# Residual loads and attention-sum stores (the `xr` ring and `x1` traffic) issued from the GpSimd queue instead of the Sync queue

A Trainium2 kernel in raw Bass, reviewed for correctness before it was run.

## The reference

~~~python
import numpy as np
import jax
import jax.numpy as jnp
def _softmax(x, axis=-1):
    return jax.nn.softmax(x, axis=axis)
def _gelu(x):
    return jax.nn.gelu(x, approximate=True)
def _silu(x):
    return jax.nn.silu(x)
def _sigmoid(x):
    return jax.nn.sigmoid(x)
def _layernorm(x, axis=-1, eps=1e-05):
    m = jnp.mean(x, axis=axis, keepdims=True)
    v = jnp.var(x, axis=axis, keepdims=True)
    return (x - m) / jnp.sqrt(v + eps)
def _scatter_add(tgt, idx, src, axis=0):
    return tgt.at[idx].add(src)
def _segment_sum(src, seg, n):
    return jax.ops.segment_sum(src, seg, n)
kernel_name = 'mk_decoder_preln_d1_seqx_r4_574ece'
def setup_inputs(seed: int=0):
    np.random.seed(seed)
    _w = jnp.asarray
    def _rec_inputs():
        import jax
        import jax.numpy as jnp
        _rk = jax.random.key(seed)
        x = 7.22e-05 + 1 * jax.random.normal(jax.random.fold_in(_rk, 1), (32, 100, 512), jnp.float32)
        _lenS = 100 - jax.random.randint(jax.random.fold_in(_rk, 7), (32,), 0, max(1, 100 // 4) + 1, jnp.int32)
        _lenS2 = 361 - jax.random.randint(jax.random.fold_in(_rk, 8), (32,), 0, max(1, 361 // 4) + 1, jnp.int32)
        _ctx_512P = jax.random.normal(jax.random.fold_in(_rk, 11), (32, 16, 128), jnp.float32)
        _ctx_512c = jax.random.dirichlet(jax.random.fold_in(_rk, 511), 0.3 * jnp.ones((16,), jnp.float32), (32, 361))
        _ctx_512t = jnp.einsum('bsk,bkd->bsd', _ctx_512c, _ctx_512P)
        _ctx_512t = _ctx_512t * jax.lax.rsqrt(jnp.mean(jnp.square(_ctx_512t)) + 1e-12) * 0.953939
        ctx_512 = -0.000514642 + 1.00011 * (_ctx_512t + 0.3 * jax.random.normal(jax.random.fold_in(_rk, 611), (32, 361, 128), jnp.float32))
        return (x, ctx_512)
    x, ctx_512 = _rec_inputs()
    def _L0_attn_setup():
        import jax, jax.numpy as jnp
        import numpy as np
        EPS = 1e-06
        def rms_norm(x, scale):
            x32 = x.astype(jnp.float32)
            mean2 = jnp.mean(jnp.square(x32), axis=-1, keepdims=True)
            return x32 * jax.lax.rsqrt(mean2 + EPS) * scale
        key = jax.random.key(seed)
        ks = jax.random.split(key, 7)
        B, S, E, H, D = (2, 512, 512, 16, 128)
        w_std = 1.0 / np.sqrt(E)
        x = jax.random.normal(ks[0], (B, S, E), jnp.float32)
        wq = jax.random.normal(ks[1], (E, H, D), jnp.float32) * w_std
        wk = jax.random.normal(ks[2], (E, H, D), jnp.float32) * w_std
        wv = jax.random.normal(ks[3], (E, H, D), jnp.float32) * w_std
        wo = jax.random.normal(ks[4], (H, D, E), jnp.float32) * (1.0 / np.sqrt(H * D))
        q_scale = jnp.ones((D,), jnp.float32)
        k_scale = jnp.ones((D,), jnp.float32)
        return {'x': x, 'wq': wq, 'wk': wk, 'wv': wv, 'wo': wo, 'q_scale': q_scale, 'k_scale': k_scale}
    _L0_attn_all = _L0_attn_setup()
    _L0_attn_in = {k: v for k, v in _L0_attn_all.items() if k in ('wq', 'wk', 'wv', 'wo', 'q_scale', 'k_scale')}
    del _L0_attn_all
    def _L0_xattn_setup():
        import jax, jax.numpy as jnp
        import numpy as np
        B, S, H, NH, L = (2, 512, 512, 16, 128)
        HD = H // NH
        key = jax.random.key(seed)
        k1, k2, k3, k4, k5 = jax.random.split(key, 5)
        scale = 0.02
        return {'q': jax.random.normal(k1, (B, S, H), dtype=jnp.float32), 'latent_kv': jax.random.normal(k2, (B, S, L), dtype=jnp.float32), 'Wq': jax.random.normal(k3, (H, H), dtype=jnp.float32) * scale, 'Wkv_expand': jax.random.normal(k4, (2 * H, L), dtype=jnp.float32) * scale, 'Wout': jax.random.normal(k5, (H, H), dtype=jnp.float32) * scale}
    _L0_xattn_all = _L0_xattn_setup()
    _L0_xattn_in = {k: v for k, v in _L0_xattn_all.items() if k in ('Wq', 'Wkv_expand', 'Wout')}
    del _L0_xattn_all
    def _L0_ffn_setup():
        import jax, jax.numpy as jnp
        import numpy as np
        B, S, D = (4, 512, 512)
        DFF = 1408
        E, K, R = (8, 2, 16)
        SCALING = 32.0 / 16.0
        key = jax.random.key(seed)
        ks = jax.random.split(key, 12)
        s = lambda k, shape, scale: jax.random.normal(k, shape, dtype=jnp.float32) * scale
        return {'x': s(ks[0], (B, S, D), 1.0), 'Wg': s(ks[1], (DFF, D), 0.02), 'Wu': s(ks[2], (DFF, D), 0.02), 'Wd': s(ks[3], (D, DFF), 0.02), 'Wr': s(ks[4], (E, D), 0.02), 'Ag': s(ks[5], (E, R, D), 0.02), 'Bg': s(ks[6], (E, DFF, R), 0.02), 'Au': s(ks[7], (E, R, D), 0.02), 'Bu': s(ks[8], (E, DFF, R), 0.02), 'Ad': s(ks[9], (E, R, DFF), 0.02), 'Bd': s(ks[10], (E, D, R), 0.02)}
    _L0_ffn_all = _L0_ffn_setup()
    _L0_ffn_in = {k: v for k, v in _L0_ffn_all.items() if k in ('Wg', 'Wu', 'Wd', 'Wr', 'Ag', 'Bg', 'Au', 'Bu', 'Ad', 'Bd')}
    del _L0_ffn_all
    return {'x': x, 'ctx_512': ctx_512, 'L0_attn_wq': _L0_attn_in['wq'], 'L0_attn_wk': _L0_attn_in['wk'], 'L0_attn_wv': _L0_attn_in['wv'], 'L0_attn_wo': _L0_attn_in['wo'], 'L0_attn_q_scale': _L0_attn_in['q_scale'], 'L0_attn_k_scale': _L0_attn_in['k_scale'], 'L0_xattn_Wq': _L0_xattn_in['Wq'], 'L0_xattn_Wkv_expand': _L0_xattn_in['Wkv_expand'], 'L0_xattn_Wout': _L0_xattn_in['Wout'], 'L0_ffn_Wg': _L0_ffn_in['Wg'], 'L0_ffn_Wu': _L0_ffn_in['Wu'], 'L0_ffn_Wd': _L0_ffn_in['Wd'], 'L0_ffn_Wr': _L0_ffn_in['Wr'], 'L0_ffn_Ag': _L0_ffn_in['Ag'], 'L0_ffn_Bg': _L0_ffn_in['Bg'], 'L0_ffn_Au': _L0_ffn_in['Au'], 'L0_ffn_Bu': _L0_ffn_in['Bu'], 'L0_ffn_Ad': _L0_ffn_in['Ad'], 'L0_ffn_Bd': _L0_ffn_in['Bd']}
def reference(x, ctx_512, L0_attn_wq, L0_attn_wk, L0_attn_wv, L0_attn_wo, L0_attn_q_scale, L0_attn_k_scale, L0_xattn_Wq, L0_xattn_Wkv_expand, L0_xattn_Wout, L0_ffn_Wg, L0_ffn_Wu, L0_ffn_Wd, L0_ffn_Wr, L0_ffn_Ag, L0_ffn_Bg, L0_ffn_Au, L0_ffn_Bu, L0_ffn_Ad, L0_ffn_Bd):
    import jax
    import jax.numpy as jnp
    def _L0_attn_ref(x, wq, wk, wv, wo, q_scale, k_scale):
        import jax, jax.numpy as jnp
        import numpy as np
        EPS = 1e-06
        def rms_norm(x, scale):
            x32 = x.astype(jnp.float32)
            mean2 = jnp.mean(jnp.square(x32), axis=-1, keepdims=True)
            return x32 * jax.lax.rsqrt(mean2 + EPS) * scale
        q = jnp.einsum('bse,ehd->bshd', x, wq)
        k = jnp.einsum('bse,ehd->bshd', x, wk)
        v = jnp.einsum('bse,ehd->bshd', x, wv)
        qn = rms_norm(q, q_scale)
        kn = rms_norm(k, k_scale)
        scores = jnp.einsum('bqhd,bkhd->bhqk', qn, kn)
        attn = jax.nn.softmax(scores, axis=-1)
        out = jnp.einsum('bhqk,bkhd->bqhd', attn, v)
        return jnp.einsum('bqhd,hde->bqe', out, wo)
    def _L0_xattn_ref(q, latent_kv, Wq, Wkv_expand, Wout):
        import jax, jax.numpy as jnp
        import numpy as np
        B, S, H, NH, L = (2, 512, 512, 16, 128)
        HD = H // NH
        b, sq, _ = q.shape
        sk = latent_kv.shape[1]
        qp = q @ Wq.T
        kv = latent_kv @ Wkv_expand.T
        k, v = jnp.split(kv, 2, axis=-1)
        qh = qp.reshape(b, sq, NH, HD).transpose(0, 2, 1, 3)
        kh = k.reshape(b, sk, NH, HD).transpose(0, 2, 1, 3)
        vh = v.reshape(b, sk, NH, HD).transpose(0, 2, 1, 3)
        inv_sqrt_d = 1.0 / jnp.sqrt(jnp.float32(HD))
        scores = jnp.einsum('bhqd,bhkd->bhqk', qh, kh) * inv_sqrt_d
        causal = jnp.tril(jnp.ones((sq, sk), dtype=bool))
        scores = jnp.where(causal, scores, jnp.finfo(scores.dtype).min)
        attn = jax.nn.softmax(scores, axis=-1)
        out = jnp.einsum('bhqk,bhkd->bhqd', attn, vh)
        out = out.transpose(0, 2, 1, 3).reshape(b, sq, H)
        return out @ Wout.T
    def _L0_ffn_ref(x, Wg, Wu, Wd, Wr, Ag, Bg, Au, Bu, Ad, Bd):
        import jax, jax.numpy as jnp
        import numpy as np
        B, S, D = (4, 512, 512)
        DFF = 1408
        E, K, R = (8, 2, 16)
        SCALING = 32.0 / 16.0
        b, s, d = x.shape
        xf = x.reshape(-1, d)
        gate_base = xf @ Wg.T
        up_base = xf @ Wu.T
        base_out = jax.nn.silu(gate_base) * up_base @ Wd.T
        router_logits = xf @ Wr.T
        probs = jax.nn.softmax(router_logits.astype(jnp.float32), axis=-1)
        topw, topi = jax.lax.top_k(probs, K)
        topw = topw.astype(x.dtype)
        expert_w = jnp.sum(jax.nn.one_hot(topi, E, dtype=x.dtype) * topw[..., None], axis=1)
        def expert_step(acc, params):
            Ag_e, Bg_e, Au_e, Bu_e, Ad_e, Bd_e, we = params
            g_lora = xf @ Ag_e.T @ Bg_e.T * SCALING
            u_lora = xf @ Au_e.T @ Bu_e.T * SCALING
            h = jax.nn.silu(gate_base + g_lora) * (up_base + u_lora)
            d_delta = h @ Ad_e.T @ Bd_e.T * SCALING
            return (acc + d_delta * we[:, None], None)
        acc0 = jnp.zeros_like(base_out)
        acc, _ = jax.lax.scan(expert_step, acc0, (Ag, Bg, Au, Bu, Ad, Bd, expert_w.T))
        return (base_out + acc).reshape(b, s, d)
    x = x + _L0_attn_ref(_layernorm(x, axis=-1), L0_attn_wq, L0_attn_wk, L0_attn_wv, L0_attn_wo, L0_attn_q_scale, L0_attn_k_scale)
    x = x + _L0_xattn_ref(_layernorm(x, axis=-1), ctx_512, L0_xattn_Wq, L0_xattn_Wkv_expand, L0_xattn_Wout)
    x = x + _L0_ffn_ref(_layernorm(x, axis=-1), L0_ffn_Wg, L0_ffn_Wu, L0_ffn_Wd, L0_ffn_Wr, L0_ffn_Ag, L0_ffn_Bg, L0_ffn_Au, L0_ffn_Bu, L0_ffn_Ad, L0_ffn_Bd)
    return x
_drawn_inputs = setup_inputs
def setup_inputs(seed=0):
    import zlib
    import numpy as np
    out = dict(_drawn_inputs(seed))
    spreads = {'L0_attn_q_scale': (1.0, 0.2), 'L0_attn_k_scale': (1.0, 0.2)}
    factors = {'L0_xattn_Wq': 8.0,
     'L0_ffn_Wr': 8.0,
     'L0_ffn_Ag': 8.0,
     'L0_ffn_Bg': 8.0,
     'L0_ffn_Au': 8.0,
     'L0_ffn_Bu': 8.0,
     'L0_ffn_Ad': 8.0,
     'L0_ffn_Bd': 8.0,
     'L0_ffn_Wd': 55.868}
    for name, (base, spread) in spreads.items():
        noise = np.random.default_rng([zlib.crc32(name.encode()), seed]).standard_normal(out[name].shape)
        drawn = base * np.exp(spread * noise) if base else spread * noise
        out[name] = jnp.asarray(drawn.astype(out[name].dtype))
    for name, factor in factors.items():
        out[name] = (out[name] * factor).astype(out[name].dtype)
    return out
~~~

## The kernel before

This version passed the check below.

Parts that the change does not touch are left out, as marked.

~~~python
from contextlib import ExitStack
import numpy as np
import concourse.bass as bass
from concourse import mybir
ALU = mybir.AluOpType
ACT = mybir.ActivationFunctionType
AX = mybir.AxisListType
F32 = mybir.dt.float32
F16 = mybir.dt.float16
BF16 = mybir.dt.bfloat16
P = 128
S = 100
E = 512
KC = E // P
H = 16
D = 128
HG = 4
NHG = H // HG
GB = 5
TILES = 25
AHEAD = 4
SLOTS = 4
P_SCALE = 1024.0
ROWS = 112
ORING = 512
X_SCALE = 16.0
W_SCALE = 64.0
V_SCALE = 8.0
F = 1408
FC = F // P
NE = 8
R = 16
L = 128
CD = E // H
CV_SCALE = 32.0
H_SCALE = 8.0
LORA = 2.0
MEM = 53208
# ... lines 39 to 49 left out
def valued_at(n):
    return [u for u in range(NHG * TILES) if first_use(u) - 1 == n]
def summed_at(n):
    return [hg * TILES + t for hg in range(NHG) for t in range(TILES)
            if hg * 32 + (t * P + P - 1) // S + 2 == n]
# ... lines 55 to 58 left out
def decoder_layer(nc, x, wq, wk, wv, wo, q_scale, k_scale, ctxT_in, cwq, cwkv_in, cwo, wg, wu, wd,
                  ag, au, ad, bg, bu, bd, wr, x1, out):
    NB = x.shape[0] // S
    FULL, REST = NB // GB, NB % GB
    NT, TM = tiles_of(GB)
    GS = GB * S
    STEPS, ALL = NHG * NB, NHG * TILES
    assert NB * S == TILES * P and NB == 32
    with ExitStack() as ctx:
        def sb(name, shape, dt):
            return ctx.enter_context(nc.sbuf_tensor(name, shape, dt))
        def sem(name):
            return ctx.enter_context(nc.semaphore(name))
# ... lines 72 to 161 left out
        cut = Cut(a_rest)
        xr = cut([3, E])
        probs = cut([HG, S])
        assert cut.at <= hb_at
# ... lines 166 to 194 left out
        ps = ctx.enter_context(nc.psum_tensor("ps", [P, 8, 512], F32))
        ps_v, ps_s, ps_w, ps_o = (ps[:, b, :] for b in range(4, 8))
        names = ("ident0 ident half scales qks wld0 wld1 whi wlo xin0 xin1 xin2 bst mv var rstd xn lnT xhi "
                 "xlo qp kp sqq sqk ss ms rr qf khi klo qhi qlo qkT0 qkT1 vp ve vb0 vb1 s mx exp den rden "
                 "norm phi plo pz pT0 pT1 vlo o ohi olo w xr0 xr1 xr2 add st0 st1 st2")
        s = {n: sem("s_" + n) for n in names.split()}
        names = ("wld0 wld1 whi wlo wkv mask rank y yn_in ctx out bst mv var rstd yn lnT lnhi lnlo "
                 "qp qpe ck cke v ve sc mx sub exp den rden norm pT pTe pv ohi olo w x2 "
                 "rl top rexp chain spread mT mTe a am ahi alo base gb sg0 ub lora gs us sgs "
                 "h hhi hlo ad dt dsum dhi dlo yp add moved")
        c = {n: sem("c_" + n) for n in names.split()}
        block = ctx.enter_context(nc.Block())
        FIRST_STEP = projected_step(0) - 4
# ... lines 208 to 213 left out
        UNITS = []
        for n in range(FIRST_STEP, STEPS):
            UNITS += [("rows", u) for u in turned_tile(n)]
            UNITS += [(m, u) for u in projected_at(n) for m in ("q", "k")]
# ... lines 218 to 225 left out
        def load_step(piece):
            return ((FIRST_STEP, FIRST_STEP, -4, -2)[piece] if piece < 4
                    else max(split_step(piece - 2) + 1, split_step(piece) - 4))
        def pieces_split(n):
# ... lines 230 to 243 left out
        def placed(u):
            return 16 * sum(len(value_runs(k)) for k in range(u % 2, u + 1, 2))
        def stored(w):
            return 16 * (w // 3 + 1)
        B_SPLIT = [98, 100, 102, 104, 106, 108, 110, 112, 114, 116, 118, 124, 126]
        B_ROWS, B_STATS, B_NORM = 111, 120, 122
        def slot_b(n):
            return 1 if n < len(B_SPLIT) else n % 2
        def fills_b(n):
            return sum(slot_b(k) == slot_b(n) for k in range(n + 1))
        def before_b(n):
            return max([k for k in range(n) if slot_b(k) == slot_b(n)], default=-1)
        def b_pieces_split(n):
            return [k for k, at in enumerate(B_SPLIT) if at == n]
        def b_pieces_loaded(n):
            return [k for k, at in enumerate(B_SPLIT) if at - 1 == n]
        def over_groups(eng, group):
            with eng.Fori(0, FULL - 1) as g:
                group(g, GB, GB)
            group(FULL - 1, GB, REST)
            if REST:
                group(FULL, REST, 0)
        LN_STATS_CHUNK, LN_ROWS_CHUNK = FC - 5, FC - 4
        OUT_PIECES = NT * (FC + 1)
        OUT_AT, OUT_AFTER = {}, (6, 6)
        for nb in (GB, REST):
            n = (OUT_PIECES - sum(OUT_AFTER)) // (nb + 1) // 6
            OUT_AT[nb] = [[0, 0, 0, 0, 6 * n]] + [[n, n, n, n, 2 * n]] * (nb - 1) + [[n, n, n, 0, 3 * n]]
            assert sum(map(sum, OUT_AT[nb])) + sum(OUT_AFTER) == OUT_PIECES
        def out_tiles_at(b, nb, last_nb):
            done = [sum(map(sum, OUT_AT[nb][:n])) // (FC + 1) for n in (max(b - 1, 0), b)]
            return range(*done) if last_nb else range(0)
        QP_BANKS = (0, 1, 4, 5)
        def early_tiles(nb):
            nt, tm = tiles_of(nb)
            return [t for t in range(nt) if -(-(t + 1) * tm // S) <= nb - 1]
        w_src = [w.rearrange("(c p) n -> p c n", p=P) for w in (wq, wk, wv)]
        wo_src = wo.rearrange("(h d) n -> d h n", d=D)
        def piece_src(k):
            hg, m = divmod(k, 4)
            return (w_src[m][:, :, hg * 512:(hg + 1) * 512] if m < 3
                    else wo_src[:, hg * HG:(hg + 1) * HG, :])
        def piece(k, hi):
            hg, m = divmod(k, 4)
            qkv_hi, qkv_lo, out_hi, out_lo = w_a[hg % 2]
            if m < 3:
                return (qkv_hi if hi else qkv_lo)[:, :, m, :]
            return (out_hi if hi else out_lo)[:, :, :]
        B_PIECES = []
        def flat(ap):
            return ap if len(ap.shape) == 2 else ap.rearrange("p a b -> p (a b)")
        def add_piece(src, chunks, width, *parts):
            B_PIECES.append((src, chunks, width, parts))
        def add_pieces(hi, lo, src, chunks, width):
            step = max(1, 2048 // width)
            src = src.rearrange("(c p) n -> p c n", p=P)
            for a in range(0, chunks, step):
                b = min(chunks, a + step)
                add_piece(src[:, a:b, :], b - a, width,
                          (flat(hi)[:, a * width:b * width], flat(lo)[:, a * width:b * width],
                           0, (b - a) * width))
        for args in ((cwq_hi, cwq_lo, cwq, KC, E), (cwo_hi, cwo_lo, cwo, KC, E),
                     (wr_hi, wr_lo, wr, KC, NE), (ag_hi, ag_lo, ag, KC, P),
                     (au_hi, au_lo, au, KC, P), (ad_hi, ad_lo, ad, FC, P),
                     (bu_hi, bu_lo, bu, 1, F)):
            add_pieces(*args)
        for hi, lo, w in ((wg_hi, wg_lo, wg), (wu_hi, wu_lo, wu)):
            for e in range(KC):
                add_piece(w.rearrange("(c p) n -> p c n", p=P)[:, e:e + 1, :], 1, F,
                          (hi[e], lo[e], 0, F))
        add_piece(bg.rearrange("(c p) n -> p c n", p=P), 1, F,
                  (xT_hi[:, 0:3, 2 * F:], xT_lo[:, 0:3, 2 * F:], 0, 9 * P),
                  (xT_hi[:, 3, 2 * F:2 * F + 2 * P], xT_lo[:, 3, 2 * F:2 * F + 2 * P], 9 * P, F))
        add_pieces(bd_hi, bd_lo, bd, 1, E)
        add_pieces(wd_hi, wd_lo, wd, FC, E)
        assert len(B_PIECES) == 20
        B_FIRST = 6
        B_IN_A = len(B_SPLIT)
        def beside_first(b):
            return range(len(B_PIECES))[B_IN_A + 2 * b:B_IN_A + 2 * b + 2]
        LINKS = 18
        @block.sync
        def _(sp):
            def rows_of(dram, t0, nb):
                nt, tm = tiles_of(nb)
                return dram[bass.ds(t0, nt * tm), :].rearrange("(t p) e -> p t e", p=tm)
            def keys_of(b0, nb, skip=0):
                return ctxT_in[skip:, :, 0:S][bass.ds(b0, nb), :, :].rearrange("b l k -> l b k")
            def load_rows(buffer, src, nb, signal):
                nt, tm = tiles_of(nb)
                sp.dma_start(buffer[0:tm, 0:nt, :], src).then_inc(c[signal], 16)
            def load_keys(src, nb):
                sp.dma_start(ctxT[:, 0:nb * S].rearrange("l (b k) -> l b k", b=nb),
                             src).then_inc(c["ctx"], 16)
            def load_piece_b(n):
                src, chunks, width, _ = B_PIECES[n]
                if before_b(n) >= 0:
                    sp.wait_ge(c["wlo"], before_b(n) + 1)
                sp.dma_start(stage_b[:, slot_b(n), 0:chunks * width].rearrange(
                    "p (c n) -> p c n", c=chunks), src).then_inc(c[f"wld{slot_b(n)}"], 16)
            def load_piece(k):
                if k >= 2:
                    sp.wait_ge(s["wlo"], k - 1)
                sp.dma_start(stages[:, k % 2, :, :], piece_src(k)).then_inc(s[f"wld{k % 2}"], 16)
            def load_x(u):
                if u >= 3:
                    sp.wait_ge(s["lnT"], u - 2)
                sp.dma_start(xin[:, u % 3, :], x[u * P:(u + 1) * P, :]).then_inc(s[f"xin{u % 3}"], 16)
            def load_residual(w):
                t = w % TILES
                if w >= 3:
                    sp.wait_ge(s[f"st{w % 3}"], stored(w - 3))
                if w >= TILES:
                    sp.wait_ge(s[f"st{(w - TILES) % 3}"], stored(w - TILES))
                src = x if w < TILES else x1
                sp.dma_start(xr[:, w % 3, :], src[t * P:(t + 1) * P, :]).then_inc(s[f"xr{w % 3}"], 16)
            def store_sum(w):
                t = w % TILES
                sp.wait_ge(s["add"], w + 1)
                sp.dma_start(x1[t * P:(t + 1) * P, :], xr[:, w % 3, :]).then_inc(s[f"st{w % 3}"], 16)
            def turn_tile(u):
                if u >= SLOTS:
                    hg, t = divmod(u - SLOTS, TILES)
                    sp.wait_ge(s["s"], hg * NB + (t * P + P - 1) // S + 1)
                if u >= 2:
                    sp.wait_ge(s[f"qkT{u % 2}"], turned(u - 2))
                sp.wait_ge(s["klo"], u + 1)
                sp.wait_ge(s["qlo"], u + 1)
                for slot in turn_slots(u):
                    sp.dma_start_transpose(qkT[:, :, slot * P:(slot + 1) * P], split[:, u % 2, :]
                                           ).then_inc(s[f"qkT{u % 2}"], 16)
            def place_values(u):
                sp.wait_ge(s["vlo"], u + 1)
                if u >= 2:
                    sp.wait_ge(s[f"vb{u % 2}"], placed(u - 2))
                for n, row, to, count in value_runs(u):
                    if n >= 3:
                        sp.wait_ge(s["o"], n - 2)
                    sp.dma_start(v[to:to + count, n % 3, :, :], vt[row:row + count, u % 2, :, :]
                                 ).then_inc(s[f"vb{u % 2}"], 16)
            def turn_probs(n):
                sp.wait_ge(s["plo"], n + 1)
                if n >= 2:
                    sp.wait_ge(s["o"], n - 1)
                sp.dma_start_transpose(pT[:, n % 2, :, :],
                                       p_split[0:ROWS, n % 2, :, :, :].rearrange("p a h k -> p (a h k)")
                                       ).then_inc(s[f"pT{n % 2}"], 16)
            for n in range(FIRST_STEP, STEPS + 3):
                for u in valued_at(n - 1):
                    place_values(u)
                for w in summed_at(n - 1):
                    store_sum(w)
                    if w + 2 < ALL:
                        load_residual(w + 2)
                if n == -3:
                    load_residual(0)
                    load_residual(1)
                for u in loaded_tile(n):
                    load_x(u)
                for k in pieces_loaded(n):
                    load_piece(k)
                if n == FIRST_STEP + 1:
                    for m, scale in enumerate((q_scale, k_scale)):
                        sp.dma_start(qf[:, m, :], scale.rearrange("d o -> o d").to_broadcast([P, D])
                                     ).then_inc(s["scales"], 16)
                for k in b_pieces_loaded(n):
                    if k == 0:
                        sp.wait_ge(s["w"], 3 * TILES)
                        sp.dma_start(cwkv[:, :], cwkv_in).then_inc(c["wkv"], 16)
                    load_piece_b(k)
                if n == B_ROWS:
                    sp.wait_ge(s["wlo"], 4 * NHG)
                    for w in range(3 * TILES, 3 * TILES + NT):
                        sp.wait_ge(s[f"st{w % 3}"], stored(w))
                    load_rows(yn, rows_of(x1, 0, GB), GB, "yn_in")
                    load_keys(keys_of(0, GB), GB)
                if 0 <= n + 1 < STEPS:
                    turn_probs(n + 1)
                for u in projected_at(n - 1):
                    turn_tile(u)
            def layer(g, nb, nxt):
                nt, tm = tiles_of(nb)
                t0 = sp.snap(g * GS) if nxt == GB else g * GS
                b0 = sp.snap(g * GB) if nxt == GB else g * GB
                if nxt:
                    ahead, keys = rows_of(x1[GS:, :], t0, nxt), keys_of(b0, nxt, GB)
                    sp.wait_ge(c["v"], g * GB + nb)
                    load_keys(keys, nxt)
                    sp.wait_ge(c["moved"], g + 1)
                    sp.wait_ge(c["yn"], g * 2 * NT + 2 * nt)
                    load_rows(yn, ahead, nxt, "yn_in")
                    sp.wait_ge(c["lnT"], (g + 1) * 2 * NT + tiles_of(nxt)[0])
                    load_rows(yn, ahead, nxt, "y")
                sp.wait_ge(c["add"], g * NT + nt)
                b0 = sp.snap(g * GB) if nxt == GB else g * GB
                sp.dma_start(rows_of(out, b0 * S, nb), y[0:tm, 0:nt, :]).then_inc(c["out"], 16)
            for n in range(B_IN_A, len(B_PIECES)):
                load_piece_b(n)
            sp.wait_ge(c["lnT"], NT)
            load_rows(yn, rows_of(x1, 0, GB), GB, "y")
            for w in range(ALL - 3, ALL):
                sp.wait_ge(s[f"st{w % 3}"], stored(w))
            over_groups(sp, layer)
            sp.wait_ge(c["out"], 16 * (FULL + (REST > 0)))
        @block.gpsimd
        def _(pool):
            pool.memset(half[:, :], -0.5).then_inc(s["half"], 1)
            pool.memset(ident[:, :], 0.0).then_inc(s["ident0"], 1)
            pool.wait_ge(s["ident0"], 1)
            pool.affine_select(out=ident[:, :], in_=ident[:, :], compare_op=ALU.not_equal, fill=1.0,
                               base=0, pattern=[[-1, P]], channel_multiplier=1).then_inc(s["ident"], 1)
            pool.wait_ge(s["half"], 1)
            pool.memset(one[:, :], 1.0).then_inc(c["mask"], 1)
            pool.memset(ident16[:, :], 0.0).then_inc(c["mask"], 1)
            pool.memset(mask[:, :, :], 0.0).then_inc(c["mask"], 1)
            pool.wait_ge(c["mask"], 3)
            pool.affine_select(out=ident16[:, :], in_=ident16[:, :], compare_op=ALU.not_equal,
                               fill=1.0, base=0, pattern=[[-1, P]],
                               channel_multiplier=1).then_inc(c["mask"], 1)
            pool.affine_select(out=mask[0:S, :, :], in_=mask[0:S, :, :], compare_op=ALU.is_ge,
                               fill=-1e30, base=0, pattern=[[0, HG], [-1, S]],
                               channel_multiplier=1).then_inc(c["mask"], 1)
            def ln_power(u):
                pool.wait_ge(s["var"], u + 1)
                pool.tensor_tensor(rstd[:, u % 2:u % 2 + 1], var[:, :], half[:, 0:1],
                                   ALU.pow).then_inc(s["rstd"], 1)
            def rms_power(u):
                pool.wait_ge(s["ms"], u + 1)
                pool.tensor_tensor(rr[:, u % 2, :], ms[:, u % 2, :], half[:, 0:2 * HG],
                                   ALU.pow).then_inc(s["rr"], 1)
            def norm(n):
                pool.wait_ge(s["rden"], n + 1)
                pool.tensor_tensor(probs[0:S, :, :], probs[0:S, :, :],
                                   rden[0:S, :].unsqueeze(2).to_broadcast([S, HG, S]),
                                   ALU.mult).then_inc(s["norm"], 1)
            def probs_lo(n):
                pool.wait_ge(s["phi"], n + 1)
                pool.tensor_tensor(p_split[0:S, n % 2, 1, :, 0:S], probs[0:S, :, :],
                                   p_split[0:S, n % 2, 0, :, 0:S], ALU.subtract).then_inc(s["plo"], 1)
            def power(a, b, tm, count):
                pool.wait_ge(c["var"], count)
                pool.tensor_tensor(stats[3][0:tm, a:b], stats[2][0:tm, a:b], half[0:tm, a:b],
                                   ALU.pow).then_inc(c["rstd"], 1)
            pool.memset(p_split[:, :, :, :, :], 0.0).then_inc(s["pz"], 1)
            for n in range(FIRST_STEP, STEPS):
                for u in projected_at(n - 1):
                    rms_power(u)
                for u in normed_tile(n):
                    ln_power(u)
                if 0 <= n + 1 < STEPS:
                    norm(n + 1)
                    probs_lo(n + 1)
                if n == B_STATS:
                    power(0, NT, TM, 1)
            pool.wait_ge(s["wlo"], 4 * NHG)
            for e in range(NE):
                pool.memset(rank[:, :, e:e + 1], float(NE - e)).then_inc(c["rank"], 1)
            def layer(g, nb, nxt):
                gs = nb * S
                for j in range(FC):
                    for i in range(3):
                        if i == 0:
                            pool.wait_ge(c["sg0"], g * FC + j + 1)
                            pool.wait_ge(c["ub"], g * FC + j + 1)
                        else:
                            pool.wait_ge(c["sgs"], g * 2 * FC + 2 * j + i)
                            pool.wait_ge(c["us"], g * 2 * FC + 2 * j + i)
                        if j:
                            pool.wait_ge(c["hlo"], g * 3 * FC + 3 * (j - 1) + i + 1)
                        pool.tensor_tensor(hh[:, i, 0:gs], gate[:, i, 0:gs],
                                           ub[:, 0:gs] if i == 0 else up[:, i - 1, 0:gs],
                                           ALU.mult).then_inc(c["h"], 1)
                    if nxt and j == LN_STATS_CHUNK:
                        nt, tm = tiles_of(nxt)
                        power(0, nt, tm, (g + 1) * (NT + 1) + 1)
                if nxt:
                    cross_attention(g + 1, nxt, nb)
            def cross_attention(g, nb, last_nb):
                nt, tm = tiles_of(nb)
                for b in range(nb):
                    for i in range(4):
                        pool.wait_ge(c["rden"], g * 4 * GB + 4 * b + i + 1)
                        pool.tensor_tensor(cprobs[0:S, i, :, :], cprobs[0:S, i, :, :],
                                           crden[0:S, i, :].unsqueeze(2).to_broadcast([S, HG, S]),
                                           ALU.mult).then_inc(c["norm"], 1)
                for t in range(nt):
                    power(t, t + 1, tm, g * (NT + 1) + t + 2)
                if last_nb:
                    pool.wait_ge(c["out"], g * 16)
                pool.wait_ge(c["x2"], g * NT + nt)
                pool.tensor_tensor(y[0:tm, 0:nt, :], yn[0:tm, 0:nt, :],
                                   one[0:tm, :].unsqueeze(2).to_broadcast([tm, nt, E]),
                                   ALU.mult).then_inc(c["moved"], 1)
            cross_attention(0, GB, 0)
            over_groups(pool, layer)
        @block.scalar
        def _(act):
            def split_hi(k):
                act.wait_ge(s[f"wld{k % 2}"], 16 * (k // 2 + 1))
                if k >= 8:
                    act.wait_ge(s["w"], TILES * (k // 4 - 1))
                act.activation(piece(k, True), stages[:, k % 2, :, :], ACT.Copy,
                               scale=W_SCALE).then_inc(s["whi"], 1)
            def split_b_hi(n):
                _, _, _, parts = B_PIECES[n]
                act.wait_ge(c[f"wld{slot_b(n)}"], 16 * fills_b(n))
                if n < 6:
                    act.wait_ge(s["w"], 3 * TILES)
                elif n == 6:
                    act.wait_ge(s["wlo"], 4 * NHG)
                elif n < 11:
                    act.wait_ge(s["vp"], 3 * TILES + F // P)
                    act.wait_ge(s["kp"], 3 * TILES + F // P)
                elif n < 15:
                    act.wait_ge(s["vp"], 3 * TILES + 2 * F // P)
                    act.wait_ge(s["kp"], 3 * TILES + 2 * F // P)
                elif n == 15:
                    act.wait_ge(s["vp"], ALL)
                    act.wait_ge(s["kp"], ALL)
                else:
                    act.wait_ge(s["w"], ALL)
                for hi, _, a, b in parts:
                    src = stage_b[:, slot_b(n), a:b]
                    if len(hi.shape) == 3:
                        src = src.rearrange("p (c n) -> p c n", c=hi.shape[1])
                    op = act.activation(hi, src, ACT.Copy, scale=W_SCALE)
                op.then_inc(c["whi"], 1)
            def rows_hi(u):
                act.wait_ge(s["lnT"], u + 1)
                act.activation(xT_hi[:, :, u * P:(u + 1) * P],
                               bank("rows", u).rearrange("p (c t) -> p c t", c=KC),
                               ACT.Copy).then_inc(s["xhi"], 1)
            def squares(u):
                for m, kind in enumerate(("q", "k")):
                    act.wait_ge(s[kind + "p"], u + 1)
                    if u or m:
                        act.wait_ge(s["ss"], 2 * u + m)
                    act.activation(sq[:, :, :], bank(kind, u).rearrange("p (h d) -> p h d", d=D),
                                   ACT.Square).then_inc(s["sq" + kind], 1)
            def split_qk(u):
                part = split[:, u % 2, :].rearrange("p (m a h d) -> p m a h d", m=2, a=2, h=HG)
                act.wait_ge(s["rr"], u + 1)
                if u >= 2:
                    act.wait_ge(s[f"qkT{u % 2}"], turned(u - 2))
                for h in range(HG):
                    act.activation(part[:, 1, 0, h, :], bank("k", u)[:, h * D:(h + 1) * D], ACT.Copy,
                                   scale=rr[:, u % 2, HG + h:HG + h + 1]).then_inc(s["khi"], 1)
                act.wait_ge(s["qf"], u + 1)
                act.activation(part[:, 0, 0, :, :], qf[:, :, :], ACT.Copy).then_inc(s["qhi"], 1)
            def exponentials(n):
                act.wait_ge(s["mx"], n + 1)
                if n:
                    act.wait_ge(s["plo"], n)
# ... lines 597 to 614 left out
            def take_o_hi(n):
# ... lines 616 to 623 left out
                op.then_inc(s["ohi"], 1)
            for n in range(FIRST_STEP, STEPS + 2):
                if 0 <= n - 2 < STEPS:
                    take_o_hi(n - 2)
                if 0 <= n + 1 < STEPS:
                    exponentials(n + 1)
                for u in valued_at(n):
# ... lines 631 to 633 left out
                for u in projected_at(n - 1):
                    split_qk(u)
                if 0 <= n + 1 < STEPS:
                    probs_hi(n + 1)
                for k in pieces_split(n):
# ... lines 639 to 741 left out
        def _(dve):
# ... lines 743 to 747 left out
            def split_b_lo(n):
                _, _, _, parts = B_PIECES[n]
                dve.wait_ge(c["whi"], n + 1)
                for hi, lo, a, b in parts:
                    src = stage_b[:, slot_b(n), a:b]
                    if len(hi.shape) == 3:
                        src = src.rearrange("p (c n) -> p c n", c=hi.shape[1])
                    op = dve.scalar_tensor_tensor(out=lo, in0=src, scalar=W_SCALE, in1=hi,
                                                  op0=ALU.mult, op1=ALU.subtract)
                op.then_inc(c["wlo"], 1)
            def ln_stats(u):
# ... lines 759 to 763 left out
                if u:
                    dve.wait_ge(s["rstd"], u)
                dve.tensor_scalar(var[:, :], mv[:, u % 2, 1:2], 1e-5, 1 / X_SCALE ** 2, ALU.add,
                                  ALU.mult).then_inc(s["var"], 1)
            def ln_rows(u):
# ... lines 769 to 778 left out
            def sum_squares(u, m):
                i = u % 2
                dve.wait_ge(s["sq" + "qk"[m]], u + 1)
                dve.tensor_reduce(ss[:, i, m * HG:(m + 1) * HG], sq[:, :, :], AX.X,
                                  ALU.add).then_inc(s["ss"], 1)
            def mean_square(u):
                i = u % 2
                dve.wait_ge(s["ss"], 2 * u + 2)
                dve.tensor_scalar(ms[:, i, :], ss[:, i, :], 1.0 / D,
                                  1e-6 * (X_SCALE * W_SCALE) ** 2, ALU.mult,
                                  ALU.add).then_inc(s["ms"], 1)
            def scale_q(u):
                dve.wait_ge(s["rr"], u + 1)
# ... lines 792 to 835 left out
            def add_wo(w):
                dve.wait_ge(s["w"], w + 1)
                dve.wait_ge(s[f"xr{w % 3}"], 16 * (w // 3 + 1))
                dve.scalar_tensor_tensor(out=xr[:, w % 3, :], in0=ps_w[:, :],
                                         scalar=1.0 / (V_SCALE * W_SCALE), in1=xr[:, w % 3, :],
                                         op0=ALU.mult, op1=ALU.add).then_inc(s["add"], 1)
            def row_stats(count, a, b, tm):
                bst, mv, var, _ = stats
# ... lines 844 to 850 left out
                dve.tensor_scalar(var[0:tm, a:b], mv[0:tm, a:b, 1], 1e-5, 1 / X_SCALE ** 2,
                                  ALU.add, ALU.mult).then_inc(c["var"], 1)
            def norm_row(out_rows, t, tm, rstd_count):
                _, mv, _, rstd = stats
# ... lines 855 to 866 left out
            def first_rows(g, nb):
                nt, tm = tiles_of(nb)
                for t in range(nt):
                    norm_row(yn, t, tm, g * (NT + 1) + 1)
            for n in range(FIRST_STEP, STEPS + 3):
                for w in summed_at(n - 1):
                    add_wo(w)
                if 0 <= n + 1 < STEPS:
                    largest_scores(n + 1)
                if 0 <= n - 2 < STEPS:
                    take_o_lo(n - 2)
                for u in projected_at(n - 1):
# ... lines 879 to 882 left out
                if n == -4:
# ... lines 884 to 886 left out
                    dve.wait_ge(s["qks"], 1)
                if 0 <= n + 1 < STEPS:
                    inverse_sum(n + 1)
                for u in valued_at(n):
# ... lines 891 to 909 left out
            def add_out(g, t, tm):
# ... lines 911 to 913 left out
                dve.scalar_tensor_tensor(out=y[0:tm, t, :], in0=ps[0:tm, 7, :],
                                         scalar=1 / (H_SCALE * W_SCALE), in1=y[0:tm, t, :],
                                         op0=ALU.mult, op1=ALU.add).then_inc(c["add"], 1)
            def sum_down(g, gs):
                dve.wait_ge(c["ad"], g * FC + FC)
# ... lines 919 to 923 left out
                dve.tensor_tensor(tmp[:, 0, 0:gs], tmp[:, 0, 0:gs], tmp[:, 1, 0:gs],
                                  ALU.add).then_inc(c["dsum"], 1)
                dve.wait_ge(c["dhi"], g + 1)
                dve.tensor_tensor(d_lo[:, 0:gs], tmp[:, 0, 0:gs], d_hi[:, 0:gs],
                                  ALU.subtract).then_inc(c["dlo"], 1)
            def cross_attention(g, nb, last_nb):
# ... lines 930 to 957 left out
                def sum_probs(b, i):
                    n = g * 4 * GB + 4 * b + i
                    dve.wait_ge(c["exp"], n + 1)
                    dve.tensor_reduce(cden[0:S, i, :], cprobs[0:S, i, :, :], AX.X,
                                      ALU.add).then_inc(c["den"], 1)
                    dve.wait_ge(c["den"], n + 1)
                    dve.reciprocal(crden[0:S, i, :], cden[0:S, i, :]).then_inc(c["rden"], 1)
                def add_residual(t):
                    dve.wait_ge(c["w"], g * NT + t + 1)
                    dve.scalar_tensor_tensor(out=yn[0:tm, t, :], in0=ps[0:tm, t, :],
                                             scalar=1 / (CV_SCALE * W_SCALE), in1=yn[0:tm, t, :],
                                             op0=ALU.mult, op1=ALU.add).then_inc(c["x2"], 1)
                    dve.wait_ge(c["x2"], g * NT + t + 1)
                    row_stats(g * 2 * NT + nt + t, t, t + 1, tm)
# ... lines 972 to 1008 left out
            def layer(g, nb, nxt):
# ... lines 1010 to 1025 left out
                dve.wait_ge(c["rexp"], g + 1)
                link(dve.tensor_reduce(col["d"][0:tm, 0:nt], p, AX.X, ALU.add))
                link(dve.reciprocal(col["r"][0:tm, 0:nt], col["d"][0:tm, 0:nt]))
                link(dve.tensor_tensor(p, p, wide("r"), ALU.mult))
                for k, w in enumerate(("w1", "w2")):
# ... lines 1031 to 1037 left out
                    if k == 0:
                        link(dve.scalar_tensor_tensor(out=p, in0=sel[0][0:tm, 0:nt, :], scalar=-2.0,
                                                      in1=p, op0=ALU.mult, op1=ALU.add))
                for k in range(4):
                    dve.tensor_copy(spread[0:tm, 0:nt, k, :, :],
# ... lines 1043 to 1061 left out
                for j in range(FC):
# ... lines 1063 to 1065 left out
                    for i in (1, 2):
# ... lines 1067 to 1070 left out
                        dve.tensor_tensor(gate[:, i, 0:gs], ps[:, 2 * i, 0:gs], gb[:, 0:gs],
                                          ALU.add).then_inc(c["gs"], 1)
                        dve.wait_ge(c["ub"], g * FC + j + 1)
                        dve.scalar_tensor_tensor(out=up[:, i - 1, 0:gs], in0=ps[:, 2 * i + 1, 0:gs],
                                                 scalar=H_SCALE / (X_SCALE * W_SCALE),
                                                 in1=ub[:, 0:gs], op0=ALU.mult,
                                                 op1=ALU.add).then_inc(c["us"], 1)
                        if i == 1:
                            lo_h(0, j)
# ... lines 1080 to 1094 left out
        def _(pe):
# ... lines 1096 to 1164 left out
            def project_wo(w):
# ... lines 1166 to 1169 left out
                if w:
                    pe.wait_ge(s["add"], w)
                at = w * P % ORING
                three(ps_w[:, :], [(oT_hi[:, h, at:at + P], oT_lo[:, h, at:at + P], out_hi[:, h, :],
                                    out_lo[:, h, :]) for h in range(HG)]).then_inc(s["w"], 1)
            for n in range(FIRST_STEP, STEPS + 2):
                if 0 <= n + 1 < STEPS:
                    scores(n + 1)
                for u in valued_at(n):
# ... lines 1179 to 1181 left out
                for u in projected_at(n):
                    project_qk(u)
                if 0 <= n - 1 < STEPS:
                    mix_values(n - 1)
                for w in summed_at(n):
                    project_wo(w)
            pe.wait_ge(s["add"], ALL)
            pe.wait_ge(c["wlo"], B_FIRST)
            pe.wait_ge(c["wkv"], 16)
            pe.wait_ge(c["mask"], 5)
            def turn_row(count, src, t, tm, bank):
                pe.wait_ge(c["yn"], count + t + 1)
                for e in range(KC):
                    mm = pe.transpose(ps[:, bank, e * tm:(e + 1) * tm],
                                      src[0:tm, t, e * P:(e + 1) * P], ident[0:tm, 0:tm])
                mm.then_inc(c["lnT"], 1)
            def chunks(w):
# ... lines 1199 to 1202 left out
            def project_out(g, piece, tm):
# ... lines 1204 to 1207 left out
                elif j == 0:
                    pe.wait_ge(c["add"], g * NT + t)
                h_hi, h_lo, w_hi, w_lo = ((hb_hi[:, j, a:b], hb_lo[:, j, a:b], wd_hi[:, j, :],
                                           wd_lo[:, j, :]) if j < FC else
# ... lines 1212 to 1227 left out
            def cross_attention(g, nb, last_nb):
# ... lines 1229 to 1337 left out
                if last_nb:
                    pe.wait_ge(c["add"], (g - 1) * NT + tiles_of(last_nb)[0])
            def layer(g, nb, nxt):
                nt, tm = tiles_of(nb)
# ... lines 1342 to 1381 left out
def kernel(x, ctx_512, L0_attn_wq, L0_attn_wk, L0_attn_wv, L0_attn_wo, L0_attn_q_scale,
# ... lines 1383 to 1388 left out
    B = x.shape[0]
# ... lines 1390 to 1414 left out
    args = [nc.dram_tensor(f"in_{n}", a.shape, F32, kind="ExternalInput").ap()
            for n, a in laid.items()]
    args.append(nc.dram_tensor("x1", (B * S, E), F32, kind="Internal").ap())
    args.append(nc.dram_tensor("out", (B * S, E), F32, kind="ExternalOutput").ap())
# ... lines 1419 to 1422 left out
~~~

## The change

The Sync engine carries the transposes, value placements and weight loads of the first phase, and the residual loads and `x1` stores shared its queue. The change moves `load_residual` and `store_sum` unchanged to GpSimd, behind that step's `norm` and `probs_lo`, so that their waits on `add` and `st*` no longer hold up Sync's stream. GpSimd's loop runs to `STEPS + 3` so that the last three sums are still stored. The semaphores `xr*`, `st*` and `add` keep their meaning and their counts.

~~~diff
--- before.py
+++ after.py
@@ -348,20 +348,8 @@
             def load_x(u):
                 if u >= 3:
                     sp.wait_ge(s["lnT"], u - 2)
                 sp.dma_start(xin[:, u % 3, :], x[u * P:(u + 1) * P, :]).then_inc(s[f"xin{u % 3}"], 16)
-            def load_residual(w):
-                t = w % TILES
-                if w >= 3:
-                    sp.wait_ge(s[f"st{w % 3}"], stored(w - 3))
-                if w >= TILES:
-                    sp.wait_ge(s[f"st{(w - TILES) % 3}"], stored(w - TILES))
-                src = x if w < TILES else x1
-                sp.dma_start(xr[:, w % 3, :], src[t * P:(t + 1) * P, :]).then_inc(s[f"xr{w % 3}"], 16)
-            def store_sum(w):
-                t = w % TILES
-                sp.wait_ge(s["add"], w + 1)
-                sp.dma_start(x1[t * P:(t + 1) * P, :], xr[:, w % 3, :]).then_inc(s[f"st{w % 3}"], 16)
             def turn_tile(u):
                 if u >= SLOTS:
                     hg, t = divmod(u - SLOTS, TILES)
                     sp.wait_ge(s["s"], hg * NB + (t * P + P - 1) // S + 1)
@@ -390,15 +378,8 @@
                                        ).then_inc(s[f"pT{n % 2}"], 16)
             for n in range(FIRST_STEP, STEPS + 3):
                 for u in valued_at(n - 1):
                     place_values(u)
-                for w in summed_at(n - 1):
-                    store_sum(w)
-                    if w + 2 < ALL:
-                        load_residual(w + 2)
-                if n == -3:
-                    load_residual(0)
-                    load_residual(1)
                 for u in loaded_tile(n):
                     load_x(u)
                 for k in pieces_loaded(n):
                     load_piece(k)
@@ -483,17 +464,36 @@
             def power(a, b, tm, count):
                 pool.wait_ge(c["var"], count)
                 pool.tensor_tensor(stats[3][0:tm, a:b], stats[2][0:tm, a:b], half[0:tm, a:b],
                                    ALU.pow).then_inc(c["rstd"], 1)
+            def load_residual(w):
+                t = w % TILES
+                if w >= 3:
+                    pool.wait_ge(s[f"st{w % 3}"], stored(w - 3))
+                if w >= TILES:
+                    pool.wait_ge(s[f"st{(w - TILES) % 3}"], stored(w - TILES))
+                src = x if w < TILES else x1
+                pool.dma_start(xr[:, w % 3, :], src[t * P:(t + 1) * P, :]).then_inc(s[f"xr{w % 3}"], 16)
+            def store_sum(w):
+                t = w % TILES
+                pool.wait_ge(s["add"], w + 1)
+                pool.dma_start(x1[t * P:(t + 1) * P, :], xr[:, w % 3, :]).then_inc(s[f"st{w % 3}"], 16)
             pool.memset(p_split[:, :, :, :, :], 0.0).then_inc(s["pz"], 1)
-            for n in range(FIRST_STEP, STEPS):
+            for n in range(FIRST_STEP, STEPS + 3):
                 for u in projected_at(n - 1):
                     rms_power(u)
                 for u in normed_tile(n):
                     ln_power(u)
                 if 0 <= n + 1 < STEPS:
                     norm(n + 1)
                     probs_lo(n + 1)
+                for w in summed_at(n - 1):
+                    store_sum(w)
+                    if w + 2 < ALL:
+                        load_residual(w + 2)
+                if n == -3:
+                    load_residual(0)
+                    load_residual(1)
                 if n == B_STATS:
                     power(0, NT, TM, 1)
             pool.wait_ge(s["wlo"], 4 * NHG)
             for e in range(NE):
~~~

## The check

The check is the build for the chip, then a run in the instruction-level simulator with its race detector on. The run must end, and the outputs must be finite and agree with the reference within bounds. The ways it can end:

A. it passes
B. a data race: two accesses to the same memory (SBUF, PSUM or DRAM) that nothing orders, a PSUM bank conflict among them
C. a semaphore race: a wait that different increments can meet, or an increment or clear that is not ordered with a wait and can change what the wait sees
D. deadlock or hang: instructions wait on each other for ever, whether the build finds the cycle, the simulator stops, or the run times out
E. NaN or inf turns up in an output or on the way
F. wrong values: finite, but they differ from the reference by more than the check allows
G. a read of memory that was never written or still holds another tile's data, or an access out of bounds
H. the build refuses the kernel: no space, an operand or instruction that the hardware rules do not allow, or a check of the builder such as low-precision accumulation
I. the chip stops the program with an error

## The review, before the run

**Counts of the moved code.** `summed_at` gives at most one tile per step, since 128-row tiles advance faster than 100-row batches. The last four tiles, w=96..99, have n=126..129, so they are stored at steps 127..130. `range(FIRST_STEP, STEPS + 3)` reaches 130, so all 100 are stored. Steps 128..130 add only stores and, at step 128, `load_residual(99)`: `0 <= n + 1 < STEPS` closes `norm`, and projections and row norms end earlier.

**Deadlock.** At step n DVE runs `add_wo(w)` before `inverse_sum(n+1)`. GpSimd waits on `rden` in `norm(n+1)` before it waits on `add`, so that sum is already done. `xr` for w+2 is issued when w is stored, at least two steps before its use. `load_residual(w+2)` waits for store w-1, issued in an earlier step. PE's `s["add"], ALL` wait does not depend on later GpSimd work. No cycle found.

**Semaphores.** `st{w%3}` and `xr{w%3}` now rise only from GpSimd DMAs. Load w waits for `stored(w - 3)`, and store w waits for `add`, which needs load w. One increment per semaphore is therefore in flight. Sync's waits at `B_ROWS` (tiles 75..78) and before `over_groups` remain valid across engines.

**`xr` slots and `x1`.** Slot reuse is guarded by `stored(w - 3)`. Reading `x1` back is guarded by `stored(w - TILES)`. The first `yn` load waits on the stores of its rows. These stay safe.

**Build rules.** They are plain fp32 copies of 128×512 with no cast or transpose, legal on the GpSimd queue. Numerics are unchanged.

**What Sync loses.** `store_sum` also made Sync wait on DVE. Before the change, Sync's last iteration (n=130) executed `wait_ge(s["add"], 100)`. Everything after its loop was thereby ordered behind the whole attention phase: every `mix_values`, `take_o_*`, `project_wo` and `add_wo`.

Now Sync's last phase-A waits come from `turn_probs(127)` at n=126: `plo` ≥ 128 and `o` ≥ 126. It then falls through to `for n in range(B_IN_A, len(B_PIECES)): load_piece_b(n)`.

- Piece 13 uses slot 1 and waits `c["wlo"]` ≥ 13, which DVE reaches at step 126.
- Piece 14 is the first user of slot 0. `before_b(14)` is -1, so `load_piece_b` emits no wait and writes 1408 columns of `stage_b[:, 0, :]` at once.
- Piece 15 waits `wlo` ≥ 14, past the end of DVE's attention loop, so it is covered.

At piece 14's issue these may still be outstanding: the transpose of step 127 reading `p_split` and writing `pT`; `mix_values(126)` and `(127)` reading `v` and `pT`; three `take_o` steps into `oT`; `project_wo` 96..99; and the last residual loads and stores on `xr`.

`slot_b` returns 1 for all thirteen pieces staged beside attention. That suggests slot 0 lies over memory attention still uses. `MEM` is nearly the whole usable partition, so overlays are expected. If slot 0 covers `p_split`, `pT`, `v`, `vt`, `oT` or `xr`, nothing orders the two. If it covers only `qkT`, `split` or `probs`, the remaining waits suffice. The layout lines are not shown, so this cannot be closed.

**Second loose end.** The stores of w=97..99 read `xr` from GpSimd's queue. Only Sync waits for them, after the piece loads. Phase-B writers over `[a_rest, hb_at)` could formerly sit behind later DMAs of the same queue. The Trainium skill's DMA page says a shared queue is not an ordering. A detector that credits queue order would nevertheless lose that edge here.

**Earlier Sync work.** `load_x`, `load_piece`, `turn_tile`, `place_values` and `cwkv` carry explicit waits (`lnT`, `wlo`, `klo`/`qlo`, `o`, `w`). They do not need the removed ones.

**Least trusted place.** The unguarded first load into slot 0 of `stage_b` after Sync's loop.

A 0.39, B 0.50, C 0.02, D 0.03, E 0.01, F 0.02, G 0.01, H 0.015, I 0.005

Forecast: B

## The result

The version failed with a data race.

~~~text
RaceCondition: Single-core race (core 0)
WRITE(mem) without proper synchronization with prior op READ(mem) that updates s_pT0 to 1024, but this WRITE only waited on s_pT0 >= 1008. Both are SDMA packets (numbered per (queue, engine) ring, over the whole run, in the order their producers registered them): prior is packets on HWDGE queue of SP (qSPDynamicHW) engines 0,1,2,3,4,5,6,7,8,9,10,11,12,13,14,15 (#531 on engine 0); current is packets on HWDGE queue of SP (qSPDynamicHW) engines 0,1,2,3,4,5,6,7,8,9,10,11,12,13,14,15 (#536 on engine 0): the two DMAs spray these bytes over their engines differently (or the simulator does not know wh [cut]
Prior Instruction I-1696 :  SP DmaTransposeAnt wait:S[s_o]>=125 out=[dt.float16@mem_set+71376:[[106416, 128], [112, 8], [1, 112]]] in=[dt.float16@mem_set+73168:[[106416, 112], [1, 1024]]] tile_src_rows=16 tile_src_cols=128  update:S[s_pT0]+=16
Current Instruction I-1708 :  SP DMACopy out=[dt.float32@mem_set+35681:[[53208, 128], [1, 1408]]] in=[dt.float32@in_wu_set+540672:[[1408, 128], [1, 1408]]] queue=qSPDynamicHW mode=Copy oob_is_err=True cce_op=AluOpType.bypass single_packet=False ant_dge_precooked=True  update:S[c_wld0]+=16
~~~

## The repair

A later version passed the same check. Against the failing version:

~~~diff
--- before.py
+++ after.py
@@ -412,18 +412,19 @@
                     load_keys(keys, nxt)
                     sp.wait_ge(c["moved"], g + 1)
                     sp.wait_ge(c["yn"], g * 2 * NT + 2 * nt)
                     load_rows(yn, ahead, nxt, "yn_in")
                     sp.wait_ge(c["lnT"], (g + 1) * 2 * NT + tiles_of(nxt)[0])
                     load_rows(yn, ahead, nxt, "y")
                 sp.wait_ge(c["add"], g * NT + nt)
                 b0 = sp.snap(g * GB) if nxt == GB else g * GB
                 sp.dma_start(rows_of(out, b0 * S, nb), y[0:tm, 0:nt, :]).then_inc(c["out"], 16)
+            sp.wait_ge(s["o"], STEPS)
             for n in range(B_IN_A, len(B_PIECES)):
                 load_piece_b(n)
             sp.wait_ge(c["lnT"], NT)
             load_rows(yn, rows_of(x1, 0, GB), GB, "y")
             for w in range(ALL - 3, ALL):
                 sp.wait_ge(s[f"st{w % 3}"], stored(w))
             over_groups(sp, layer)
             sp.wait_ge(c["out"], 16 * (FULL + (REST > 0)))
         @block.gpsimd
@@ -528,18 +529,20 @@
                                            ALU.mult).then_inc(c["norm"], 1)
                 for t in range(nt):
                     power(t, t + 1, tm, g * (NT + 1) + t + 2)
                 if last_nb:
                     pool.wait_ge(c["out"], g * 16)
                 pool.wait_ge(c["x2"], g * NT + nt)
                 pool.tensor_tensor(y[0:tm, 0:nt, :], yn[0:tm, 0:nt, :],
                                    one[0:tm, :].unsqueeze(2).to_broadcast([tm, nt, E]),
                                    ALU.mult).then_inc(c["moved"], 1)
+            for w in range(ALL - 3, ALL):
+                pool.wait_ge(s[f"st{w % 3}"], stored(w))
             cross_attention(0, GB, 0)
             over_groups(pool, layer)
         @block.scalar
         def _(act):
             def split_hi(k):
                 act.wait_ge(s[f"wld{k % 2}"], 16 * (k // 2 + 1))
                 if k >= 8:
                     act.wait_ge(s["w"], TILES * (k // 4 - 1))
                 act.activation(piece(k, True), stages[:, k % 2, :, :], ACT.Copy,
~~~

## Which parts matter

Each of these was run through the same check:

- only the part of the repair at lines 421 to 421 (from `for n in range(B_IN_A, len(B_PIECES)):`) of the failing version: failed with a data race, as before
- only the part of the repair at lines 537 to 537 (from `cross_attention(0, GB, 0)`) of the failing version: failed with a data race, as before

## Why

**What was lost.** The change moves `store_sum` off the Sync queue, and its `wait_ge(s["add"], w + 1)` goes with it. That line guarded the store. It was also the last thing that held Sync back at the end of attention. The last four tiles, w = 96..99, are stored at steps 127..130, so Sync used to wait for `add` = 100 before leaving its loop. `add_wo(99)` follows `project_wo(99)`, which PE issues at step 129, after `mix_values(127)` at step 128. Leaving the loop therefore meant that all 128 steps were mixed.

**What remained.** Sync's last attention wait is in `turn_probs(127)`, at step 126: `plo` ≥ 128 and `o` ≥ 126. `o` = 126 covers the mixes of steps 0..125. The even transposes known to be done are then 0, 2, ..., 124. That is 63 of them, and 63 × 16 = 1008, the value in the message.

**The two instructions.** The prior one waits for `S[s_o]>=125`, so it is `turn_probs(126)`. It is the 64th increment of `pT0`, and 64 × 16 = 1024. The current one reads `in_wu_set+540672`, and 540672 / 1408 = 384, so it is the fourth chunk of `wu`. Seven pieces precede `wg`, then come four of `wg` and four of `wu`, so this is piece 14.

Piece 13 is in slot 1 and waits for `wlo` ≥ 13, which says nothing about transpose 126. Piece 14 is the first user of slot 0. `before_b(14)` is -1, so `load_piece_b` emits no wait.

**The overlap, in bytes per partition.** Piece 14 writes from 35681 × 4 = 142724 to 148356. The transpose reads 1024 fp16 values from 73168 × 2 = 146336 to 148384. They share 146336 to 148356. The transpose's output in `pT`, 142752 to 144544, also lies inside the write, so `mix_values(126)` was exposed too. Both DMAs are on the SP queue, and the tool did not accept that as an order.

**The repair.** `sp.wait_ge(s["o"], STEPS)` stands before the piece loads and requires all 128 mixes. `mix_values(126)` consumes transpose 126, so its completion covers both the read of `p_split` and the use of `pT`. This is a real wait that restores the lost order for the mixes, though not for the later `project_wo` and `add_wo`, which the old wait on `add` also covered.

The second part makes GpSimd wait for `st` of w = 97..99 (528, 528 and 544) before `cross_attention(0, GB, 0)`. These stores read `xr` and now run from GpSimd's queue. In the failing version, as far as it is printed, only Sync waits for them, shortly before `over_groups`. GpSimd could go on to write cross-attention buffers while they were in flight.

The part runs show that each half alone still ends in a data race, so both are needed. With only the second half, Sync's unguarded load is untouched. With only the first half, something that the GpSimd wait orders must still race.

**Not settled.** The message of the run with only the first half is not printed. A cross-attention buffer laid over `xr` is the likely conflict, but the layout lines are left out. Nor is it shown what covered those stores before the change. A credit for order within the SP queue would fit.

## On a chip

Yes, it could do harm: piece 14 can land on `p_split` or `pT` before transpose 126 or `mix_values(126)` has read them, which would give wrong attention values without an error. This rests on the code and the addresses in the message. It also rests on the Trainium skill's DMA page, which says that nothing orders DMAs across the 16 engines and that sharing a queue does not replace a semaphore wait.

## The review in hindsight

The review was right, and the deciding step was to ask what Sync had lost: "`store_sum` also made Sync wait on DVE." It counted the last remaining wait as `o` ≥ 126 and found that piece 14 "emits no wait". It also listed `p_split` and `pT` among the buffers slot 0 might cover. The message names exactly that load.

One count was short. Among the work outstanding it lists "the transpose of step 127 reading `p_split`". `o` ≥ 126 proves only the mixes of steps 0..125, so transpose 126 was unproven as well, and that is the one the tool reported. This did not change the forecast.

The "second loose end", the stores of w = 97..99 on GpSimd's queue, points at the area of the second half of the repair. The part runs show that half to be needed, though the racing pair is not printed. The 0.39 left for a pass reflected the layout lines, which are left out.

## What to carry to other kernels

When DMAs move from one engine's queue to another, list the waits that leave with them and ask what later code on the old engine relied on them. Pay most attention to the end of a loop and to the first, unguarded use of a buffer slot. Then look at the new queue: the moved DMAs still in flight need to be ordered, for example by a semaphore wait, before whatever reuses memory they read or write. A shared DMA queue does not stand in for such a wait, as the Trainium skill's DMA page states; for the pair here, which it says may be spread differently over the engines, the tool did not accept it either.
